# Re-timing the first half's value projection, the second normalisation pass and the depthwise-convolution strips in the slot schedule

A Trainium2 kernel in raw Bass, reviewed for correctness before it was run.

## The reference

~~~python
import numpy as np
import jax
import jax.numpy as jnp
def _softmax(x, axis=-1):
    return jax.nn.softmax(x, axis=axis)
def _gelu(x):
    return jax.nn.gelu(x, approximate=True)
def _silu(x):
    return jax.nn.silu(x)
def _sigmoid(x):
    return jax.nn.sigmoid(x)
def _layernorm(x, axis=-1, eps=1e-05):
    m = jnp.mean(x, axis=axis, keepdims=True)
    v = jnp.var(x, axis=axis, keepdims=True)
    return (x - m) / jnp.sqrt(v + eps)
def _scatter_add(tgt, idx, src, axis=0):
    return tgt.at[idx].add(src)
def _segment_sum(src, seg, n):
    return jax.ops.segment_sum(src, seg, n)
kernel_name = 'mk_conv_preact_d2_conv_nhwc384_r4_81de7d'
def setup_inputs(seed: int=0):
    np.random.seed(seed)
    _w = jnp.asarray
    def _rec_inputs():
        import jax
        import jax.numpy as jnp
        _gk = jax.random.key(seed)
        x = -0.0001476 + 0.9999 * jax.random.normal(jax.random.fold_in(_gk, 1), (32, 56, 56, 96), jnp.float32)
        return x
    x = _rec_inputs()
    def _L0_conv_setup():
        import jax, jax.numpy as jnp
        import numpy as np
        B, H, W, C = (32, 56, 56, 96)
        HEADS, K, PAD, STRIDE = (12, 3, 1, 2)
        KK = K * K
        key = jax.random.key(seed)
        ks = jax.random.split(key, 5)
        x = jax.random.normal(ks[0], (B, H, W, C), jnp.float32)
        W_v = jax.random.normal(ks[1], (C, C), jnp.float32) / np.float32(np.sqrt(C))
        W_a = jax.random.normal(ks[2], (C, KK * KK * HEADS), jnp.float32) / np.float32(np.sqrt(C))
        b_a = jnp.zeros((KK * KK * HEADS,), jnp.float32)
        W_o = jax.random.normal(ks[3], (C, C), jnp.float32) / np.float32(np.sqrt(C))
        b_o = jnp.zeros((C,), jnp.float32)
        return {'x': x, 'W_v': W_v, 'W_a': W_a, 'b_a': b_a, 'W_o': W_o, 'b_o': b_o}
    _L0_conv_all = _L0_conv_setup()
    _L0_conv_in = {k: v for k, v in _L0_conv_all.items() if k in ('W_v', 'W_a', 'b_a', 'W_o', 'b_o')}
    del _L0_conv_all
    def _L1_conv_setup():
        import jax, jax.numpy as jnp
        import numpy as np
        from jax import lax
        key = jax.random.key(seed)
        k1, k2 = jax.random.split(key)
        x = jax.random.normal(k1, (16, 28, 28, 96), dtype=jnp.float32)
        w = jax.random.normal(k2, (3, 3, 96, 1), dtype=jnp.float32)
        return {'x': x, 'w': w}
    _L1_conv_all = _L1_conv_setup()
    _L1_conv_in = {k: v for k, v in _L1_conv_all.items() if k in ('w',)}
    del _L1_conv_all
    return {'x': x, 'L0_conv_W_v': _L0_conv_in['W_v'], 'L0_conv_W_a': _L0_conv_in['W_a'], 'L0_conv_b_a': _L0_conv_in['b_a'], 'L0_conv_W_o': _L0_conv_in['W_o'], 'L0_conv_b_o': _L0_conv_in['b_o'], 'L1_conv_w': _L1_conv_in['w']}
def reference(x, L0_conv_W_v, L0_conv_W_a, L0_conv_b_a, L0_conv_W_o, L0_conv_b_o, L1_conv_w):
    import jax
    import jax.numpy as jnp
    def _L0_conv_ref(x, W_v, W_a, b_a, W_o, b_o):
        import jax, jax.numpy as jnp
        import numpy as np
        B, H, W, C = (32, 56, 56, 96)
        HEADS, K, PAD, STRIDE = (12, 3, 1, 2)
        KK = K * K
        b, hh, ww, c = x.shape
        hd = c // HEADS
        h, w = (-(-hh // STRIDE), -(-ww // STRIDE))
        scale = hd ** (-0.5)
        ii = (jnp.arange(h) * STRIDE)[:, None] + jnp.arange(K)
        jj = (jnp.arange(w) * STRIDE)[:, None] + jnp.arange(K)
        v = x @ W_v
        v_pad = jnp.pad(v, ((0, 0), (PAD, PAD), (PAD, PAD), (0, 0)))
        v_patch = v_pad[:, ii[:, :, None, None], jj[None, None, :, :], :]
        v_un = v_patch.transpose(0, 1, 3, 2, 4, 5).reshape(b, h * w, KK, HEADS, hd).transpose(0, 3, 1, 2, 4)
        x_pool = x.reshape(b, h, STRIDE, w, STRIDE, c).mean(axis=(2, 4))
        a = x_pool @ W_a + b_a
        a = a.reshape(b, h * w, HEADS, KK, KK).transpose(0, 2, 1, 3, 4)
        a = jax.nn.softmax(a * scale, axis=-1)
        out = jnp.einsum('bnpqk,bnpkd->bnpqd', a, v_un)
        out = out.transpose(0, 2, 3, 1, 4).reshape(b, h, w, K, K, c).transpose(0, 1, 3, 2, 4, 5)
        folded = jnp.zeros((b, hh + 2 * PAD, ww + 2 * PAD, c), x.dtype)
        folded = folded.at[:, ii[:, :, None, None], jj[None, None, :, :], :].add(out)
        y = folded[:, PAD:PAD + hh, PAD:PAD + ww, :]
        return y @ W_o + b_o
    def _L1_conv_ref(x, w):
        import jax, jax.numpy as jnp
        import numpy as np
        from jax import lax
        kh, kw, C, mult = w.shape
        w_clip = jnp.clip(w, -1.0, 1.0)
        binary_kernel = w_clip + lax.stop_gradient(jnp.sign(w_clip) - w_clip)
        k = binary_kernel.reshape(kh, kw, 1, C * mult)
        out = lax.conv_general_dilated(x, k, window_strides=(1, 1), padding='SAME', rhs_dilation=(1, 1), dimension_numbers=('NHWC', 'HWIO', 'NHWC'), feature_group_count=C)
        return out
    def _gn(v, G=32, eps=1e-05):
        B_, H_, W_, C_ = v.shape
        g = v.reshape(B_, H_, W_, G, C_ // G)
        m = jnp.mean(g, axis=(1, 2, 4), keepdims=True)
        s = jnp.var(g, axis=(1, 2, 4), keepdims=True)
        return ((g - m) / jnp.sqrt(s + eps)).reshape(v.shape)
    def _ln_c(v, eps=1e-06):
        m = jnp.mean(v, axis=-1, keepdims=True)
        s = jnp.var(v, axis=-1, keepdims=True)
        return (v - m) / jnp.sqrt(s + eps)
    def _ln_t(v, eps=1e-05):
        m = jnp.mean(v, axis=-1, keepdims=True)
        s = jnp.var(v, axis=-1, keepdims=True)
        return (v - m) / jnp.sqrt(s + eps)
    def _to_tokens(v):
        B_, H_, W_, C_ = v.shape
        return v.reshape(B_, H_ * W_, C_)
    def _from_tokens(t, like):
        return t.reshape(like.shape)
    x = x + _L0_conv_ref(_gn(x), L0_conv_W_v, L0_conv_W_a, L0_conv_b_a, L0_conv_W_o, L0_conv_b_o)
    x = x + _L1_conv_ref(_gn(x), L1_conv_w)
    return x
_drawn_inputs = setup_inputs
def setup_inputs(seed=0):
    import zlib
    import numpy as np
    out = dict(_drawn_inputs(seed))
    spreads = {'L0_conv_b_a': (0.0, 0.58), 'L0_conv_b_o': (0.0, 0.1)}
    factors = {}
    for name, (base, spread) in spreads.items():
        noise = np.random.default_rng([zlib.crc32(name.encode()), seed]).standard_normal(out[name].shape)
        drawn = base * np.exp(spread * noise) if base else spread * noise
        out[name] = jnp.asarray(drawn.astype(out[name].dtype))
    for name, factor in factors.items():
        out[name] = (out[name] * factor).astype(out[name].dtype)
    return out
~~~

## The kernel before

This version deadlocked:

~~~text
DeadlockException: Deadlock detected!
simulate(): machine quiescent with 36 timeline(s) still parked — deadlock:
  core 0 I-104: parked on SemWait { wait: SyncWait { sync_type: semaphore, id: 115, ant_name: Some("smooth_step"), wait_mode: sem_ge_imm, wait_value: Some(28), wait_reg: None }, receive_overhead_ns: 0 }
  core 0 I-1342: parked on SemWait { wait: SyncWait { sync_type: semaphore, id: 105, ant_name: Some("prod_ready"), wait_mode: sem_ge_imm, wait_value: Some(96), wait_reg: None }, receive_overhead_ns: 8 }
  core 0 I-1344: parked on DeviceAcquire { device: Engine { engine: Activation, component: WAIT_STAGE }, role: OTHER, parts: DeviceParts { mask: 65535, mode: 0 } }
  core 0 I-1346: parked on DeviceAcquire { device: Engine { engine: Activation, component: WAIT_STAGE }, role: OTHER, parts: DeviceParts { mask: 65535, mode: 0 } }
  core 0 I-1348: parked on DeviceAcquire { device: Engine { engine: Activation, component: WAIT_STAGE }, role: OTHER, parts: DeviceParts { mask: 65535, mode: 0 } }
  core 0 I-1350: parked on DeviceAcquire { device: Engine { engine: Activation, component: WAIT_STAGE }, role: OTHER, parts: DeviceParts { mask: 65535, mode: 0 } }
  core 0 I-1352: parked on DeviceAcquire { device: Engine { engine: Activation, component: WAIT_STAGE }, role: OTHER, parts: DeviceParts { mask: 65535, mode: 0 } }
  core 0 I-1354: parked on DeviceAcquire { device: Engine { engine: Activation, component: WAIT_STAGE }, role: OTHER, parts: DeviceParts { mask: 65535, mode: 0 } }
[cut]
~~~

~~~python
import concourse.bass as bass
from concourse import mybir
from contextlib import ExitStack
BATCH, SIDE, CH = 32, 56, 96
HEADS, DIM, TAPS = 12, 8, 3
GROUP = 3
WIN = SIDE // 2
GRID = WIN + 1
PIX = SIDE * SIDE
PAD_P = SIDE + 2
PAD_V = SIDE + 3
TP, TT = 112, PIX // 112
HALF = WIN // 2
UNIT = HALF * WIN
ROWS = (HALF + 1, HALF)
PIX0 = (0, SIDE // 2 - 1)
PIXN = (SIDE // 2 + 2, SIDE // 2 + 1)
V_ROWS = 2 * (HALF - 1) + 5
KK = TAPS * TAPS
QN = KK * HEADS
PN = TAPS * HEADS
SCALE = float(DIM) ** -0.5
AXIS = {
    0: [(0, [(0, 1, 0)]), (1, [(0, 1, 1)]), (2, [(0, 1, 2)])],
    1: [(0, [(0, 2, 0)]), (1, [(0, 2, 1)]), (2, [(0, 2, 2), (1, 0, 0)]), (3, [(1, 0, 1)]), (4, [(1, 0, 2)])],
}
CLASSES = [(1, 1), (1, 0), (0, 1), (0, 0)]
TERMS = [(c, rv, cv, [(r, cols[0], TAPS if len(cols) == 2 else cols[0][1]) for r in rows])
         for c, (pr, pc) in enumerate(CLASSES) for rv, rows in AXIS[pr] for cv, cols in AXIS[pc]]
SLOTS = len(TERMS) // 2
LAST = [max(n for n, t in enumerate(TERMS) if t[0] == c) // 2 for c in range(4)]
BODY = 2 * SLOTS
LAG = 3
PRODUCTS = 4
V_CUTS = ((0, 8, 16, 23, 30), (0, 8, 15, 22, 29))
PARTS = 2
STACKED = PARTS * (TAPS + 1) * HEADS
SELS = TAPS + 1
PART_UP = 4096.0
V, LOG, IN, OUT, GA, GB, CONV = "values", "logits", "in", "out", "mean", "variance", "conv"
MAX, SUM, INV = "maximum", "sum", "inverse"
SUB, MUL, LOW = "less the maximum", "times the inverse", "second part"
EXP, UP, HIGH = "exponential", "scaled up", "first part"
AT = {
    "not pre": (0, 8, 16, 28, 39, 51),
    V: ((27, 30, 33, 33), (62, 63, 65, 67)),
    LOG: ((19, 19, 21, 21, 21, 22, 22, 23, 23), (39, 39, 42, 43, 48, 48, 48, 51, 53)),
    IN: (5, 7, 7, 8, 9, 10, 10),
    OUT: (55, 56, 56, 57, 59, 59, 60),
    GA: (13, 3),
    GB: (17, 9),
    "gn scale": (15, 9),
    "squares": (13, 6),
    "pooled": (9, 34),
    "pool normed": (17, 37),
    MAX: ((24, 24, 27, 27), (56, 57, 57, 58)),
    SUB: ((26, 27, 28, 29, 30, 30, 32, 33, 34), (58, 59, 59, 62, 64, 64, 64, 65, 66)),
    EXP: ((33, 36, 37), (64, 65, 67)),
    SUM: ((36, 37, 38, 39), (70, 71, 73, 73)),
    INV: ((41, 43), (74, 75)),
    UP: ((42,), (76,)),
    MUL: ((44, 44, 45, 46, 47, 47, 48, 48, 49), (75, 76, 77, 78, 78, 79, 82, 83, 84)),
    HIGH: ((47, 48, 49), (81, 83, 86)),
    LOW: ((48, 49, 51, 51, 52, 52, 53, 54, 54), (81, 81, 84, 84, 85, 87, 88, 88, 88)),
    "normed": (18, 33),
    "start x1": 4,
    "start acc": 3,
    "halved": (11, 11, 12),
    "rest": (12, 13, 14),
    CONV: (15, 25, 28, 31, 34, 37, 40),
    "conv added": (18, 27, 30, 33, 36, 39, 42),
}
PRE = [g for g in range(BODY)
       if TERMS[2 * (g % SLOTS)][0] == TERMS[2 * (g % SLOTS) + 1][0] and g not in AT["not pre"]]
CUTS = (0, 19, 38, SIDE)
STRIPS, STRIP = 7, SIDE // 7
CONV_SLOTS = 2
def pieces(*kinds):
    return sorted([(at % BODY, at // BODY, kind, h, n) for kind in kinds for h in range(2)
                   for n, at in enumerate(AT[kind][h])], key=lambda p: p[0])
USES = sorted(pieces(V, LOG) + [(at, 0, kind, g, 0) for kind in (GA, GB) for g, at in enumerate(AT[kind])]
              + [(at, 0, kind, 0, n) for kind in (IN, OUT, CONV) for n, at in enumerate(AT[kind])],
              key=lambda p: p[0])
READS = [u for u in USES if u[2] != CONV]
assert not any(at < u[0] < at + CONV_SLOTS for at in AT[CONV] for u in USES)
SOFT = pieces(MAX, SUM, INV)
FINE = pieces(SUB, MUL, LOW)
SMOOTH = pieces(EXP, UP, HIGH)
def done(listed, home, *what):
    n = next(n for n, p in enumerate(listed) if p[2:] == what)
    return upto(len(listed), home + listed[n][1], n + 1)
def upto(per_body, i, n):
    return (i + 1) * per_body + n
def before_in_bank(n):
    if n >= 2:
        return n - 2, 0
    return max(m for m in range(len(USES)) if m % 2 == n), 1
def build_program(nc, x, W_v, W_a, b_a, W_o, b_o, w_conv, ident, group, select, out):
    F32, F16 = mybir.dt.float32, mybir.dt.float16
    ALU, ACT, AX = mybir.AluOpType, mybir.ActivationFunctionType, mybir.AxisListType
    ctx = ExitStack()
    with ctx:
        def sb(name, shape, dt=F32):
            return ctx.enter_context(nc.sbuf_tensor(name, shape, dt))
        def sem(name):
            return ctx.enter_context(nc.semaphore(name))
        idn = sb("idn", [TP, TP])
        grp = sb("grp", [CH, CH])
        sel = sb("sel", [STACKED, SELS, CH], F16)
        wv = sb("wv", [CH, CH])
        wo = sb("wo", [CH, CH])
        wa = sb("wa", [CH, KK, KK, HEADS])
        ba = sb("ba", [QN, KK])
        bo = sb("bo", [CH, 1])
        wc = sb("wc", [CH, KK])
        sg = sb("sg", [CH, KK])
        sg2 = sb("sg2", [CH, KK])
        half_neg = sb("half_neg", [CH, 1])
        eps = sb("eps", [CH, 1])
        quarter = sb("quarter", [CH, 1])
        dg = sb("dg", [CH, KK, CH], F16)
        tok_in = sb("tok_in", [TP, TT, CH])
        tok_out = sb("tok_out", [TP, 2, 4, CH])
        X0 = sb("X0", [CH, PIX])
        XN = sb("XN", [CH, PIXN[0], SIDE])
        X1 = sb("X1", [CH, SIDE, SIDE])
        ACC = sb("ACC", [CH, SIDE, SIDE])
        XP = [sb(f"XP{p}", [CH, PAD_P, PAD_P], F16) for p in range(PARTS)]
        VAL = [sb(f"VAL{h}", [CH, V_ROWS, PAD_V]) for h in range(2)]
        pc = sb("pc", [CH, PIXN[0], WIN])
        pooled = sb("pooled", [CH, ROWS[0], WIN])
        att = [sb(f"att{h}", [QN, KK, ROWS[h] * WIN]) for h in range(2)]
        top = [sb(f"top{h}", [QN, ROWS[h] * WIN]) for h in range(2)]
        parts = [sb(f"part{p}", [QN, KK, ROWS[0], GRID], F16) for p in range(PARTS)]
        stack = [sb(f"stack{h}", [STACKED, TAPS, KK, HALF + 1, GRID], F16) for h in range(2)]
        prod = sb("prod", [CH, PRODUCTS, 2, UNIT])
        sums = sb("sums", [CH, 2, 8])
        squares = sb("squares", [CH, 2, 2])
        spill = sb("spill", [CH, 8])
        nmean = sb("nmean", [CH, 2])
        gvar = sb("gvar", [CH, 2])
        gve = sb("gve", [CH, 2])
        rstd = sb("rstd", [CH, 2])
        rstd_4 = sb("rstd_4", [CH, 1])
        shift = sb("shift", [CH, 1])
        bc = [ctx.enter_context(nc.psum_tensor(f"bc{b}", [128, 2, 512], F32)) for b in range(2)]
        acc = [ctx.enter_context(nc.psum_tensor(f"acc{b}", [128, 512], F32)) for b in range(2)]
        side = [ctx.enter_context(nc.psum_tensor(f"side{b}", [128, 512], F32)) for b in range(2)]
        weights_in = sem("weights_in")
        weights_up = sem("weights_up")
        pads_zero = sem("pads_zero")
        rims_zero = sem("rims_zero")
        bcast_full = sem("bcast_full")
        prod_ready = sem("prod_ready")
        summed = sem("summed")
        y_added = sem("y_added")
        side_full = sem("side_full")
        side_read = sem("side_read")
        xn_ready = sem("xn_ready")
        pool_step = sem("pool_step")
        pool_normed = sem("pool_normed")
        soft_step = sem("soft_step")
        fine_step = sem("fine_step")
        smooth_step = sem("smooth_step")
        pre_added = sem("pre_added")
        stacked = [sem(f"stacked{h}") for h in range(2)]
        gn_square = sem("gn_square")
        gn_scale = sem("gn_scale")
        acc_init = sem("acc_init")
        x1_init = sem("x1_init")
        halved = sem("halved")
        rest_ready = sem("rest_ready")
        conv_added = sem("conv_added")
        x_in = sem("x_in")
        y_out = [sem(f"y_out{b}") for b in range(2)]
        N_W = 8 + KK
        N_UP = 8 + KK
        N_PADS = 3 + 2 + PARTS
        RESTACK = 16 * 4 * PARTS * TAPS // 2
        x_v = x.rearrange("b h w c -> b (h w) c").rearrange("b (p t) c -> b p t c", t=TT)
        out_v = out.rearrange("b h w c -> b (h w) c").rearrange("b (p t) c -> b p t c", t=TT)
        X0t = X0[:, :].rearrange("c (p t) -> c t p", t=TT)
        ACCf = ACC[:, :, :].rearrange("c h w -> c (h w)")
        ACCt = ACCf.rearrange("c (p t) -> c t p", t=TT)
        X0i = X0[:, :].rearrange("c (h w) -> c h w", w=SIDE)
        wa_in = X1[:, :, :].rearrange("c h w -> c (h w)")[:, 0:KK * QN]
        sel_in = ACCf[0:STACKED, 0:SELS * CH].rearrange("r (s c) -> r s c", c=CH)
        def a4(h):
            return att[h][:, :, :].rearrange("r k (i j) -> r k i j", j=WIN)
        def use_on(use, s1, s2, cv):
            _, late, kind, which, _ = use
            if kind in (OUT, CONV) or (kind in (GA, GB) and which == 1):
                return cv
            return s2 if late else s1
        def chunks(kind, g):
            return (8 if g else 7) if kind == GA else (1 if g else 2)
        def store_no(i, k):
            return 16 * ((4 - k % 2) * (i - 1) + k // 2 + 1)
        def until(eng, sm, value):
            if not isinstance(value, int) or value > 0:
                eng.wait_ge(sm, value)
        def skip(eng, sm, n=1):
            eng.drain().then_inc(sm, n)
        def steps(eng, body):
            body(-1, True, False, False)
            body(0, True, True, False)
            with eng.Fori(1, BATCH - 1) as i:
                body(i, True, True, True)
            body(BATCH - 1, False, True, True)
            body(BATCH, False, False, True)
        block = ctx.enter_context(nc.Block())
        @block.sync
        def _(sp):
            for dst, src in ((idn[:, :], ident), (grp[:, :], group), (wv[:, :], W_v), (wo[:, :], W_o),
                             (bo[:, :], b_o.rearrange("(c o) -> c o", o=1)),
                             (wa_in, W_a)):
                sp.dma_start(dst, src).then_inc(weights_in, 16)
            sp.dma_start(sel_in, select).then_inc(weights_in, 16)
            ba_v = b_a.rearrange("(n q k) -> q n k", n=HEADS, q=KK)
            for q in range(KK):
                sp.dma_start(ba[q * HEADS:(q + 1) * HEADS, :], ba_v[q]).then_inc(weights_in, 16)
            sp.dma_start(wc[:, :], w_conv).then_inc(weights_in, 16)
            for b in range(2):
                sp.sem_inc(y_out[b], 16)
            def restack(home, h):
                for p, (sm, listed, last) in enumerate(((smooth_step, SMOOTH, (HIGH, h, 2)),
                                                        (fine_step, FINE, (LOW, h, KK - 1)))):
                    until(sp, sm, done(listed, home, *last))
                    for q in range(TAPS):
                        sp.dma_start(stack[h][p * PN:(p + 1) * PN, q, :, 0:ROWS[h], :],
                                     parts[p][q * PN:(q + 1) * PN, :, 0:ROWS[h], :]).then_inc(stacked[h], 16)
                        row = PARTS * PN + p * HEADS
                        n = ROWS[h] * GRID - 1
                        sp.dma_start(
                            stack[h][row:row + HEADS, q].rearrange("r (a b) i j -> r a b (i j)", b=TAPS)[:, :, 2, 0:n],
                            parts[p][q * PN:q * PN + HEADS].rearrange("r (a b) i j -> r a b (i j)", b=TAPS)[:, :, 0, 1:n + 1],
                        ).then_inc(stacked[h], 16)
            def body(i, s1, s2, cv):
                if s1:
                    until(sp, side_full, done(USES, i - 1, IN, 0, 6))
                    sp.dma_start(tok_in[:, :, :], x_v[i + 1]).then_inc(x_in, 16)
                if not s2 and not cv:
                    sp.wait_ge(rims_zero, 2)
                if s2:
                    restack(i - 1, 1)
                if s1:
                    restack(i, 0)
            steps(sp, body)
            for b in range(2):
                sp.wait_ge(y_out[b], store_no(BATCH + 1, b))
        @block.gpsimd
        def _(pool):
            nc.gpsimd.memset(half_neg[:, :], -0.5).then_inc(pads_zero, 1)
            nc.gpsimd.memset(quarter[:, :], 0.25).then_inc(pads_zero, 1)
            nc.gpsimd.memset(eps[:, :], 1e-5).then_inc(pads_zero, 1)
            for h in range(2):
                nc.gpsimd.memset(VAL[h][:, :, :], 0.0).then_inc(pads_zero, 1)
            for p in range(PARTS):
                nc.gpsimd.memset(parts[p][:, :, :, :], 0.0).then_inc(pads_zero, 1)
            pool.wait_ge(pads_zero, N_PADS)
            pool.wait_ge(weights_up, N_UP)
            def pooling(i, h):
                n = 0 if h == 0 else 2
                until(pool, side_read, done(READS, i, IN, 0, 6))
                until(pool, pool_step, upto(4, i, n))
                r0 = 2 * (HALF if h else 0)
                nr = 2 * min(ROWS[h], WIN)
                xv = X0i[:, r0:r0 + nr, :].rearrange("c r (w two) -> c r w two", two=2)
                nc.gpsimd.tensor_tensor(pc[:, 0:nr, :], xv[:, :, :, 0], xv[:, :, :, 1],
                                        ALU.add).then_inc(pool_step, 1)
                until(pool, pool_step, upto(4, i, n + 1))
                until(pool, side_full, done(USES, i if h else i - 1, LOG, 1 - h, KK - 1))
                pv = pc[:, 0:nr, :].rearrange("c (r two) w -> c r two w", two=2)
                nc.gpsimd.tensor_tensor(pooled[:, 0:ROWS[h], :], pv[:, :, 0, :], pv[:, :, 1, :],
                                        ALU.add).then_inc(pool_step, 1)
            def fine(home, what, h, k):
                if what == SUB:
                    if k == 0:
                        until(pool, soft_step, done(SOFT, home, MAX, h, 3))
                    nc.gpsimd.tensor_tensor(att[h][:, k, :], att[h][:, k, :], top[h][:, :],
                                            ALU.subtract).then_inc(fine_step, 1)
                elif what == MUL:
                    if k == 0:
                        until(pool, smooth_step, done(SMOOTH, home, UP, h, 0))
                    nc.gpsimd.tensor_tensor(att[h][:, k, :], att[h][:, k, :], top[h][:, :],
                                            ALU.mult).then_inc(fine_step, 1)
                else:
                    until(pool, smooth_step, done(SMOOTH, home, HIGH, h, k // 3))
                    low, high = (parts[p][:, k, 0:ROWS[h], 0:WIN] for p in (1, 0))
                    nc.gpsimd.tensor_tensor(low, a4(h)[:, k], high,
                                            ALU.subtract).then_inc(fine_step, 1)
            def pre_add(i, g):
                until(pool, prod_ready, upto(BODY, i, g + 1))
                p = prod[:, g % PRODUCTS, :, :]
                nc.gpsimd.tensor_tensor(p[:, 0, :], p[:, 0, :], p[:, 1, :], ALU.add).then_inc(pre_added, 1)
            def norm_scale(i, g):
                n = 0 if g else 2
                c = slice(g, g + 1)
                until(pool, side_read, done(READS, i, GB, g, 0))
                nc.gpsimd.tensor_tensor(gve[:, c], eps[:, :], gvar[:, c], ALU.subtract).then_inc(gn_scale, 1)
                until(pool, gn_scale, upto(6, i, n + 1))
                nc.gpsimd.tensor_tensor(rstd[:, c], gve[:, c], half_neg[:, :], ALU.pow).then_inc(gn_scale, 1)
                if not g:
                    until(pool, gn_scale, upto(6, i, n + 2))
                    nc.gpsimd.tensor_tensor(shift[:, :], nmean[:, c], rstd[:, c], ALU.mult).then_inc(gn_scale, 1)
                    nc.gpsimd.tensor_tensor(rstd_4[:, :], rstd[:, c], quarter[:, :], ALU.mult).then_inc(gn_scale, 1)
            def body(i, s1, s2, cv):
                for g in range(BODY):
                    h, s = divmod(g, SLOTS)
                    if g in PRE:
                        if s2:
                            pre_add(i, g)
                        elif g == PRE[0]:
                            skip(pool, pre_added, len(PRE))
                    for at, late, *what in FINE:
                        if at == g:
                            if s2 if late else s1:
                                fine(i - late, *what)
                            else:
                                skip(pool, fine_step)
                    for at, do, sm, n, which in ((AT["gn scale"][1], lambda: norm_scale(i, 1), gn_scale, 2, cv),
                                                 (AT["gn scale"][0], lambda: norm_scale(i, 0), gn_scale, 4, s1),
                                                 (AT["pooled"][0], lambda: pooling(i, 0), pool_step, 2, s1),
                                                 (AT["pooled"][1], lambda: pooling(i, 1), pool_step, 2, s1)):
                        if at == g:
                            if which:
                                do()
                            else:
                                skip(pool, sm, n)
            steps(pool, body)
        @block.scalar
        def _(act):
            act.wait_ge(weights_in, 16 * N_W)
            def read_use(i, n, late, kind, which, k):
                bank = side[n % 2]
                until(act, side_full, upto(len(USES), i, n + 1))
                if kind == V:
                    h = which
                    r0, r1 = V_CUTS[h][k], V_CUTS[h][k + 1]
                    if k == 0:
                        until(act, prod_ready, upto(BODY, i - late, BODY if h else SLOTS))
                    top_row = 1 - h
                    ins = nc.scalar.activation(
                        VAL[h][:, top_row + r0:top_row + r1, 1:1 + SIDE],
                        bank[0:CH, 0:(r1 - r0) * SIDE].rearrange("c (r w) -> c r w", w=SIDE), ACT.Identity)
                elif kind == LOG:
                    h, cols = which, ROWS[which] * WIN
                    until(act, fine_step, done(FINE, i - 1, LOW, h, k))
                    ins = nc.scalar.activation(att[h][:, k, :], bank[0:QN, 0:cols],
                                               ACT.Identity, bias=ba[:, k:k + 1])
                elif kind == IN:
                    if k == 0:
                        until(act, x1_init, upto(1, i, 1))
                        until(act, pool_step, upto(4, i, 0))
                    ins = nc.scalar.activation(X0t[:, 4 * k:4 * k + 4, :],
                                               bank[0:CH, 0:4 * TP].rearrange("c (t p) -> c t p", t=4), ACT.Identity,
                                               accum_out=sums[:, 0, k:k + 1])
                elif kind == OUT:
                    act.wait_ge(y_out[k % 2], store_no(i, k))
                    ins = nc.scalar.activation(tok_out[:, k % 2, :, :],
                                               bank[0:TP, 0:4 * CH].rearrange("p (t c) -> p t c", t=4), ACT.Identity)
                else:
                    g = which
                    n_in = chunks(kind, g)
                    ins = nc.scalar.activation(spill[:, 0:n_in], bank[0:CH, 0:n_in], ACT.Identity,
                                               accum_out=(nmean if kind == GA else gvar)[:, g:g + 1])
                ins.then_inc(side_read, 1)
            def store(i, k):
                until(act, side_read, done(READS, i, OUT, 0, k))
                act.dma_start(out_v[i - 1, :, 4 * k:4 * k + 4, :], tok_out[:, k % 2, :, :]).then_inc(y_out[k % 2], 16)
            def smooth(home, what, h, n):
                if what == EXP:
                    a = att[h][:, 3 * n:3 * n + 3, :]
                    until(act, fine_step, done(FINE, home, SUB, h, 3 * n + 2))
                    ins = nc.scalar.activation(a, a, ACT.Exp, scale=SCALE)
                elif what == UP:
                    until(act, soft_step, done(SOFT, home, INV, h, 1))
                    ins = nc.scalar.activation(top[h][:, :], top[h][:, :], ACT.Identity, scale=PART_UP)
                else:
                    until(act, fine_step, done(FINE, home, MUL, h, 3 * n + 2))
                    if n == 0:
                        until(act, stacked[1 - h], RESTACK * (home + 1 + h))
                        until(act, bcast_full, upto(BODY, home, BODY if h else SLOTS))
                    ins = nc.scalar.activation(parts[0][:, 3 * n:3 * n + 3, 0:ROWS[h], 0:WIN], a4(h)[:, 3 * n:3 * n + 3],
                                               ACT.Identity)
                ins.then_inc(smooth_step, 1)
            def normed(i, h):
                if h == 0:
                    until(act, gn_scale, upto(6, i, 6))
                until(act, side_read, done(READS, i if h else i - 1, V, 1 - h, 3))
                rows = slice(PIX0[h], PIX0[h] + PIXN[h])
                nc.scalar.activation(XN[:, 0:PIXN[h], :], X0i[:, rows, :], ACT.Identity,
                                     bias=shift[:, 0:1], scale=rstd[:, 0:1]).then_inc(xn_ready, 1)
            def pool_norm(i, h):
                until(act, gn_scale, upto(6, i, 6))
                until(act, pool_step, upto(4, i, 2 * h + 2))
                p = pooled[:, 0:ROWS[h], :]
                nc.scalar.activation(p, p, ACT.Identity, bias=shift[:, 0:1],
                                     scale=rstd_4[:, :]).then_inc(pool_normed, 1)
            def start_acc(i):
                until(act, side_read, done(READS, i, GA, 1, 0))
                nc.scalar.activation(ACC[:, :, :], X1[:, :, :], ACT.Identity,
                                     bias=nmean[:, 1:2]).then_inc(acc_init, 1)
            def square_1(i):
                until(act, acc_init, upto(1, i, 1))
                until(act, side_full, done(USES, i - 1, CONV, 0, STRIPS - 1))
                nc.scalar.activation(XP[1][:, 1:1 + SIDE, 1:1 + SIDE], ACC[:, :, :], ACT.Square,
                                     accum_out=squares[:, 1, 0:1]).then_inc(gn_square, 1)
            def square_0(i, n):
                if n == 0:
                    until(act, side_read, done(READS, i, GA, 0, 0))
                    until(act, side_read, done(READS, i - 1, V, 1, 3))
                else:
                    until(act, gn_square, upto(3, i, 2))
                rows = slice(n * WIN, (n + 1) * WIN)
                nc.scalar.activation(XN[:, 0:WIN, :], X0i[:, rows, :], ACT.Square, bias=nmean[:, 0:1],
                                     accum_out=squares[:, 0, n:n + 1]).then_inc(gn_square, 1)
            def start_x1(i):
                until(act, acc_init, upto(1, i, 1))
                until(act, side_read, done(READS, i - 1, IN, 0, 6))
                nc.scalar.activation(X1[:, :, :], X0i, ACT.Identity, bias=bo[:, 0:1]).then_inc(x1_init, 1)
            def half(i, part):
                if part == 0:
                    until(act, gn_scale, upto(6, i, 2))
                r0, r1 = CUTS[part], CUTS[part + 1]
                nc.scalar.activation(XP[0][:, 1 + r0:1 + r1, 1:1 + SIDE], ACC[:, r0:r1, :], ACT.Identity,
                                     scale=rstd[:, 1:2]).then_inc(halved, 1)
            def body(i, s1, s2, cv):
                more = [(at, smooth, (i - late, *what), smooth_step, s2 if late else s1) for at, late, *what in SMOOTH]
                more += [(AT["squares"][0], square_0, (i, n), gn_square, s1) for n in range(2)]
                more += [(AT["start acc"], start_acc, (i,), acc_init, cv), (AT["start x1"], start_x1, (i,), x1_init, s2),
                        (AT["squares"][1], square_1, (i,), gn_square, cv),
                         *((at, half, (i, n), halved, cv) for n, at in enumerate(AT["halved"])),
                         *((AT["pool normed"][h], pool_norm, (i, h), pool_normed, s1) for h in range(2))]
                more += [(AT["normed"][h], normed, (i, h), xn_ready, s1) for h in range(2)]
                for g in range(BODY):
                    if g == AT[V][0][0] and not s2 and not cv:
                        act.wait_ge(pads_zero, N_PADS)
                    for n, use in enumerate(USES):
                        if use[0] == g and use[2] != CONV:
                            if use_on(use, s1, s2, cv):
                                read_use(i, n, *use[1:])
                            else:
                                skip(act, side_read)
                            if use[2] == OUT and cv:
                                store(i, use[4])
                    for at, do, what, sm, on in more:
                        if at == g:
                            if on:
                                do(*what)
                            else:
                                skip(act, sm)
            steps(act, body)
        @block.vector
        def _(dve):
            dve.wait_ge(weights_in, 16 * N_W)
            nc.vector.tensor_copy(wa[:, :, :, :], wa_in.rearrange("c (n q k) -> c k q n", n=HEADS, q=KK)).then_inc(
                weights_up, 1)
            nc.vector.tensor_copy(sel[:, :, :], sel_in).then_inc(weights_up, 1)
            nc.vector.tensor_scalar(wc[:, :], wc[:, :], -1.0, 1.0, ALU.max, ALU.min).then_inc(weights_up, 1)
            dve.wait_ge(weights_up, 3)
            nc.vector.tensor_scalar(sg[:, :], wc[:, :], 0.0, None, ALU.is_gt).then_inc(weights_up, 1)
            nc.vector.tensor_scalar(sg2[:, :], wc[:, :], 0.0, None, ALU.is_lt).then_inc(weights_up, 1)
            dve.wait_ge(weights_up, 5)
            nc.vector.tensor_tensor(sg[:, :], sg[:, :], sg2[:, :], ALU.subtract).then_inc(weights_up, 1)
            dve.wait_ge(weights_up, 6)
            nc.vector.tensor_tensor(sg[:, :], sg[:, :], wc[:, :], ALU.subtract).then_inc(weights_up, 1)
            dve.wait_ge(weights_up, 7)
            nc.vector.tensor_tensor(sg[:, :], sg[:, :], wc[:, :], ALU.add).then_inc(weights_up, 1)
            for h in range(2):
                nc.vector.memset(stack[h][:, :, :, :, :], 0.0).then_inc(rims_zero, 1)
            for p in range(PARTS):
                nc.vector.memset(XP[p][:, :, :], 0.0).then_inc(rims_zero, 1)
            dve.wait_ge(weights_up, 8)
            for t in range(KK):
                nc.vector.tensor_scalar(dg[:, t, :], idn[0:CH, 0:CH], sg[:, t:t + 1], None, ALU.mult).then_inc(
                    weights_up, 1)
            def product(i, g):
                h, s = divmod(g, SLOTS)
                if s == 0:
                    until(dve, side_read, done(READS, i - 1, V, h, 3))
                (_, r0, c0, _), (_, r1, c1, _) = TERMS[2 * s:2 * s + 2]
                v0 = VAL[h][:, r0:r0 + 2 * HALF - 1:2, c0:c0 + 2 * WIN - 1:2]
                v = bass.AP(v0.tensor, v0.offset, [v0.ap[0], [(r1 - r0) * PAD_V + c1 - c0, 2], *v0.ap[1:]])
                until(dve, bcast_full, upto(BODY, i, g + 1))
                until(dve, summed, upto(BODY, i, g + 1 - PRODUCTS))
                b = bc[g % 2][0:CH, :, 0:UNIT].rearrange("c a (i j) -> c a i j", j=WIN)
                nc.vector.tensor_tensor(prod[:, g % PRODUCTS, :, :].rearrange("c a (i j) -> c a i j", j=WIN),
                                        b, v, ALU.mult).then_inc(prod_ready, 1)
            def add_class(i, h, c):
                until(dve, summed, upto(BODY, i, h * SLOTS + LAST[c] + 1))
                if h == 0 and c == 0:
                    until(dve, x1_init, upto(1, i, 1))
                    until(dve, side_full, done(USES, i, GA, 1, 0))
                pr, pq = CLASSES[c]
                r0 = 2 * HALF * h + pr
                xv = X1[:, r0:r0 + 2 * HALF - 1:2, pq:pq + 2 * WIN - 1:2]
                n = 4 * h + c
                nc.vector.scalar_tensor_tensor(xv, acc[c % 2][0:CH, 0:UNIT].rearrange("c (i j) -> c i j", j=WIN), 0.0,
                                               xv, ALU.add, ALU.add, accum_out=sums[:, 1, n:n + 1]).then_inc(y_added, 1)
            def soft(home, what, h, n):
                w = ROWS[h] * WIN
                c = slice(n * w // 4, (n + 1) * w // 4)
                by_window = att[h][:, :, :].rearrange("r k n -> r n k")
                if what == MAX:
                    if n == 0:
                        until(dve, side_read, done(READS, home, LOG, h, KK - 1))
                        until(dve, fine_step, done(FINE, home - 1, MUL, h, KK - 1))
                    ins = nc.vector.tensor_reduce(top[h][:, c], by_window[:, c, :], AX.X, ALU.max)
                elif what == SUM:
                    if n == 0:
                        until(dve, smooth_step, done(SMOOTH, home, EXP, h, 2))
                    ins = nc.vector.tensor_reduce(top[h][:, c], by_window[:, c, :], AX.X, ALU.add)
                else:
                    c = slice(n * w // 2, (n + 1) * w // 2)
                    until(dve, soft_step, done(SOFT, home, SUM, h, 2 * n + 1))
                    ins = nc.vector.reciprocal(top[h][:, c], top[h][:, c])
                ins.then_inc(soft_step, 1)
            def rest(i, part):
                until(dve, halved, upto(3, i, part + 1))
                if part == 0:
                    until(dve, gn_square, upto(3, i, 1))
                r0, r1 = CUTS[part], CUTS[part + 1]
                nc.vector.scalar_tensor_tensor(XP[1][:, 1 + r0:1 + r1, 1:1 + SIDE], ACC[:, r0:r1, :], rstd[:, 1:2],
                                               XP[0][:, 1 + r0:1 + r1, 1:1 + SIDE], ALU.mult,
                                               ALU.subtract).then_inc(rest_ready, 1)
            def add_conv(i, k):
                n = next(n for n, u in enumerate(USES) if u[2] == CONV and u[4] == k)
                until(dve, side_full, upto(len(USES), i, n + 1))
                a = ACC[:, k * STRIP:(k + 1) * STRIP, :].rearrange("c h w -> c (h w)")
                nc.vector.scalar_tensor_tensor(a, side[n % 2][0:CH, 0:STRIP * SIDE], nmean[:, 1:2], a, ALU.subtract,
                                               ALU.add).then_inc(conv_added, 1)
            add_at = {min(LAST[c] + LAG + 1, SLOTS - 1): c for c in range(3)}
            def body(i, s1, s2, cv):
                plan = [(at, soft, (i - late, *what), soft_step, s2 if late else s1) for at, late, *what in SOFT]
                plan += [(at, rest, (i, n), rest_ready, cv) for n, at in enumerate(AT["rest"])]
                plan += [(at, add_conv, (i, n), conv_added, cv) for n, at in enumerate(AT["conv added"])]
                for g in range(BODY):
                    h, s = divmod(g, SLOTS)
                    if s2:
                        product(i, g)
                    elif s == 0 and s1:
                        skip(dve, prod_ready, SLOTS)
                        skip(dve, y_added, 4)
                    if s2 and s in add_at:
                        add_class(i, h, add_at[s])
                    if s == LAG - 1 and (s2 if h else cv):
                        add_class(i if h else i - 1, 1 - h, 3)
                    for at, do, what, sm, on in plan:
                        if at == g:
                            if on:
                                do(*what)
                            else:
                                skip(dve, sm)
            steps(dve, body)
        @block.tensor
        def _(pe):
            pe.wait_ge(weights_in, 16 * N_W)
            pe.wait_ge(weights_up, N_UP)
            pe.wait_ge(rims_zero, 4)
            def fill_use(i, n, late, kind, which, k):
                bank = side[n % 2]
                m, ago = before_in_bank(n)
                if USES[m][2] == CONV:
                    until(pe, conv_added, upto(STRIPS, i - ago, USES[m][4] + 1))
                else:
                    until(pe, side_read, done(READS, i - ago - USES[m][1], *USES[m][2:]))
                if kind == CONV:
                    conv(i, n, k, 0)
                    return
                if kind == V:
                    h = which
                    r0, r1 = V_CUTS[h][k], V_CUTS[h][k + 1]
                    if k == 0:
                        until(pe, xn_ready, upto(2, i - late, h + 1))
                    last = nc.tensor.matmul(bank[0:CH, 0:(r1 - r0) * SIDE], wv[:, :], XN[:, r0:r1, :],
                                            start=True, stop=True)
                elif kind == LOG:
                    h = which
                    if k == 0:
                        until(pe, pool_normed, upto(2, i, h + 1))
                    last = nc.tensor.matmul(bank[0:QN, 0:ROWS[h] * WIN], wa[:, k, :, :],
                                            pooled[:, 0:ROWS[h], :], start=True, stop=True)
                elif kind == IN:
                    if k == 0:
                        until(pe, x_in, 16 * (i + 2))
                    for t in range(4):
                        last = nc.tensor.transpose(bank[0:CH, t * TP:(t + 1) * TP], tok_in[:, 4 * k + t, :], idn[:, :])
                elif kind == OUT:
                    if k == 0:
                        until(pe, conv_added, upto(STRIPS, i, STRIPS))
                    for t in range(4):
                        last = nc.tensor.transpose(bank[0:TP, t * CH:(t + 1) * CH], ACCt[:, 4 * k + t, :],
                                                   idn[0:CH, 0:CH])
                else:
                    g = which
                    if kind == GB:
                        until(pe, gn_square, upto(3, i, 1 if g else 3))
                    elif g:
                        until(pe, y_added, upto(8, i, 0))
                    else:
                        until(pe, side_read, done(READS, i, IN, 0, 6))
                    src = (sums if kind == GA else squares)[:, g, 0:chunks(kind, g)]
                    last = nc.tensor.matmul(bank[0:CH, 0:chunks(kind, g)], grp[:, :], src, start=True, stop=True)
                last.then_inc(side_full, 1)
            def conv(i, n, k, turn):
                steps_of = [(t, p) for p in range(PARTS) for t in range(KK)]
                per = len(steps_of) // CONV_SLOTS
                if turn == 0:
                    last_row = min((k + 1) * STRIP, SIDE - 1)
                    until(pe, rest_ready, upto(3, i, next(c for c in range(3) if last_row < CUTS[c + 1]) + 1))
                for m in range(turn * per, (turn + 1) * per):
                    t, p = steps_of[m]
                    ty, tx = divmod(t, TAPS)
                    r = k * STRIP + ty
                    ins = nc.tensor.matmul(side[n % 2][0:CH, 0:STRIP * SIDE], dg[:, t, :],
                                           XP[p][:, r:r + STRIP, tx:tx + SIDE], start=m == 0,
                                           stop=m == len(steps_of) - 1)
                if turn == CONV_SLOTS - 1:
                    ins.then_inc(side_full, 1)
            def broadcast(i, g):
                h, s = divmod(g, SLOTS)
                if s == 0:
                    until(pe, stacked[h], RESTACK * (i + 1))
                until(pe, prod_ready, upto(BODY, i, g - 1))
                for a in range(2):
                    _, _, _, who = TERMS[2 * s + a]
                    for n, ((si, qi, ki), (sj, qj, kj), which) in enumerate(who):
                        last = nc.tensor.matmul(
                            bc[g % 2][0:CH, a, 0:UNIT], sel[:, which, :],
                            stack[h][:, qi, ki * TAPS + kj, si:si + HALF, sj:sj + WIN],
                            start=(n == 0), stop=(n == len(who) - 1))
                last.then_inc(bcast_full, 1)
            def add_up(i, g):
                h, s = divmod(g, SLOTS)
                if g in PRE:
                    until(pe, pre_added, upto(len(PRE), i, PRE.index(g) + 1))
                else:
                    until(pe, prod_ready, upto(BODY, i, g + 1))
                for a in range(1 if g in PRE else 2):
                    t = 2 * s + a
                    c = TERMS[t][0]
                    first = t == 0 or TERMS[t - 1][0] != c
                    if first:
                        until(pe, y_added, upto(8, i, 4 * h + c - 1))
                    last = nc.tensor.matmul(acc[c % 2][0:CH, 0:UNIT], wo[:, :], prod[:, g % PRODUCTS, a, :],
                                            start=first, stop=s == LAST[c] and (
                                                g in PRE or t == 2 * s + 1 or TERMS[t + 1][0] != c))
                last.then_inc(summed, 1)
            def body(i, s1, s2, cv):
                for g in range(BODY):
                    h, s = divmod(g, SLOTS)
                    if s2:
                        broadcast(i, g)
                        if g >= LAG:
                            add_up(i, g - LAG)
                    elif s1 and s == 0:
                        skip(pe, bcast_full, SLOTS)
                        skip(pe, summed, SLOTS)
                    if g < LAG and cv:
                        add_up(i - 1, BODY + g - LAG)
                    for n, use in enumerate(USES):
                        if use[0] == g:
                            if use_on(use, s1, s2, cv):
                                fill_use(i, n, *use[1:])
                            else:
                                skip(pe, side_full)
                        elif use[2] == CONV and use[0] < g < use[0] + CONV_SLOTS and cv:
                            conv(i, n, use[4], g - use[0])
            steps(pe, body)
_INS = ["x", "L0_conv_W_v", "L0_conv_W_a", "L0_conv_b_a", "L0_conv_W_o", "L0_conv_b_o", "L1_conv_w"]
def kernel(**inputs):
    import numpy as np
    from concourse import bacc
    from concourse.bass_utils import run_bass_kernel_spmd
    ident = np.eye(TP, dtype=np.float32)
    chan = np.arange(CH)
    group = np.where(chan[:, None] // GROUP == chan[None, :] // GROUP, np.float32(-1.0 / (GROUP * PIX)), np.float32(0.0))
    row = np.arange(STACKED)
    shifted = row >= PARTS * PN
    head = row % HEADS == chan[:, None] // DIM
    column = np.where(shifted, TAPS, row // HEADS % TAPS)
    fed = [column == q for q in range(TAPS)] + [(column == TAPS - 1) | shifted]
    select = np.ascontiguousarray((np.stack(fed)[:, None, :] & head[None]).transpose(2, 0, 1)) * np.float32(1 / PART_UP)
    nc = bacc.Bacc("TRN2", target_bir_lowering=False, num_devices=1)
    arrays, args = {}, []
    for name in _INS:
        arrays["in_" + name] = np.ascontiguousarray(inputs[name])
    arrays["in_L1_conv_w"] = np.ascontiguousarray(np.asarray(inputs["L1_conv_w"]).reshape(KK, CH).T)
    arrays["ident"], arrays["group"], arrays["select"] = ident, group, select
    for name, a in arrays.items():
        args.append(nc.dram_tensor(name, a.shape, mybir.dt.from_np(a.dtype), kind="ExternalInput").ap())
    args.append(nc.dram_tensor("out", (BATCH, SIDE, SIDE, CH), mybir.dt.float32, kind="ExternalOutput").ap())
    build_program(nc, *args)
    r = run_bass_kernel_spmd(nc, [arrays], core_ids=[0])
    return r.results[0]["out"]
~~~

## The change

The kernel runs a three-stage software pipeline over 32 images. Each engine but SP walks 64 slots per body, and the `AT` table says in which slot each side job is issued. The change moves the half-0 value projections to slots 32, 33, 33 and 36, after the last product that reads `VAL[0]`, and moves the second `normed` to slot 36 behind them. Convolution strips 1 to 6 and their additions move earlier, into the freed slots, so the two `side` banks stay busy. All semaphore thresholds are derived from the table, so no other line has to change.

~~~diff
--- before.py
+++ after.py
@@ -42,9 +42,9 @@
 SUB, MUL, LOW = "less the maximum", "times the inverse", "second part"
 EXP, UP, HIGH = "exponential", "scaled up", "first part"
 AT = {
     "not pre": (0, 8, 16, 28, 39, 51),
-    V: ((27, 30, 33, 33), (62, 63, 65, 67)),
+    V: ((32, 33, 33, 36), (62, 63, 65, 67)),
     LOG: ((19, 19, 21, 21, 21, 22, 22, 23, 23), (39, 39, 42, 43, 48, 48, 48, 51, 53)),
     IN: (5, 7, 7, 8, 9, 10, 10),
     OUT: (55, 56, 56, 57, 59, 59, 60),
     GA: (13, 3),
@@ -61,15 +61,15 @@
     UP: ((42,), (76,)),
     MUL: ((44, 44, 45, 46, 47, 47, 48, 48, 49), (75, 76, 77, 78, 78, 79, 82, 83, 84)),
     HIGH: ((47, 48, 49), (81, 83, 86)),
     LOW: ((48, 49, 51, 51, 52, 52, 53, 54, 54), (81, 81, 84, 84, 85, 87, 88, 88, 88)),
-    "normed": (18, 33),
+    "normed": (18, 36),
     "start x1": 4,
     "start acc": 3,
     "halved": (11, 11, 12),
     "rest": (12, 13, 14),
-    CONV: (15, 25, 28, 31, 34, 37, 40),
-    "conv added": (18, 27, 30, 33, 36, 39, 42),
+    CONV: (15, 24, 26, 28, 30, 34, 37),
+    "conv added": (18, 26, 28, 30, 32, 37, 39),
 }
 PRE = [g for g in range(BODY)
        if TERMS[2 * (g % SLOTS)][0] == TERMS[2 * (g % SLOTS) + 1][0] and g not in AT["not pre"]]
 CUTS = (0, 19, 38, SIDE)
~~~

## The check

The check is the build for the chip, then a run in the instruction-level simulator with its race detector on. The run must end, and the outputs must be finite and agree with the reference within bounds. The ways it can end:

A. it passes
B. a data race: two accesses to the same memory (SBUF, PSUM or DRAM) that nothing orders, a PSUM bank conflict among them
C. a semaphore race: a wait that different increments can meet, or an increment or clear that is not ordered with a wait and can change what the wait sees
D. deadlock or hang: instructions wait on each other for ever, whether the build finds the cycle, the simulator stops, or the run times out
E. NaN or inf turns up in an output or on the way
F. wrong values: finite, but they differ from the reference by more than the check allows
G. a read of memory that was never written or still holds another tile's data, or an access out of bounds
H. the build refuses the kernel: no space, an operand or instruction that the hardware rules do not allow, or a check of the builder such as low-precision accumulation
I. the chip stops the program with an error

## The review, before the run

**Derived sizes.** There are 64 terms, so `SLOTS` is 32 and `BODY` is 64. `USES` has 51 entries per body, of which 44 are in `READS`. The builder assertion needs slots 16, 25, 27, 29, 31, 35 and 38 free of uses, and they are.

**The old stall.** V0k0 sat in slot 27. ACT waits there for `prod_ready` 96 in body 0, which is product 31. PE needed that read before filling V0k1 in slot 30, so broadcast 31 was never issued. With V0k0 in slot 32, PE has already issued broadcasts 31 and 32. Product 31 also needs `summed` through add_up 27, which PE issues in slot 30. That cycle is gone.

**New bank order.** The sequence by index is CONV1 23, CONV2 24, CONV3 25, CONV4 26, V0k0 27, V0k1 28, V0k2 29, CONV5 30, V0k3 31, CONV6 32, LOG1k0 33. Each fill waits for the reader of index n-2:
- CONV1 and CONV2 (slots 24, 26) wait for LOG0k7 and LOG0k8, read in ACT slot 23.
- CONV3 (28) waits for `conv_added` 2 from DVE slot 26, and CONV4 (30) for 3 from DVE 28.
- V0k0 (32) waits for 4 from DVE 30, and V0k1 (33) for 5 from DVE 32. DVE 32 needs broadcast 32 and add_up 28, both earlier on PE.
- V0k2 (33) waits for V0k0's read in ACT 32.
- CONV5 (34) and V0k3 (36) wait for reads in ACT 33.
- LOG1k0 (39) waits for ACT 36, and LOG1k1 (39) for `conv_added` 7 from DVE 39.

**Least trusted place: CONV6 in PE slot 37.** It waits for `conv_added` 6, which DVE also issues in slot 37, behind `SUM` in slots 36 and 37. `SUM` n=0 waits for EXP0 piece 2 in ACT slot 37. ACT gets there after reading V0k3, filled in PE slot 36, and EXP needs SUB0k8 from Pool slot 34. DVE's product 37 needs broadcast 37 and add_up 33, both issued before CONV6 blocks. Nothing in the chain needs PE past that point, so it resolves.

**Other forward-looking waits.**
- Pool slot 15 waits for GB0, read in ACT 17. PE reaches slot 17 with `pre_added` 12 only.
- Pool slot 9 waits for IN6 in slot 10. PE needs only pre-add 7 for that.
- ACT 42 waits for INV0 in DVE 43, and ACT 62 for product 63. PE fills reach both slots without those reads.

**XN reuse.** `normed(i, 1)` now shares slot 36 with the V0k3 read. Uses are emitted before `more`, and it waits on `done(READS, i, V, 0, 3)`. V1's fill in slot 62 waits for `xn_ready`.

**VAL and pads.** The `pads_zero` wait follows `AT[V][0][0]` to slot 32, ahead of the first `VAL` write. In body -1 no earlier ACT operation touches `VAL` or `parts`, since HIGH1 is skipped there and HIGH0 is at 47.

**ACC and XP.** A strip's fill waits for the `rest` part covering its last halo row, so `add_conv` cannot overtake a read of `ACC`. `square_1` waits for the previous body's last strip before overwriting `XP[1]`. `nmean[:, 1]` is replaced only after PE has waited for all seven additions.

**PSUM.** `bc` takes four banks, `acc` two and `side` two, eight in all. The PSUM page of the Trainium skill says cross-engine access to one bank and quadrant must be synchronised. The n-2 waits do that for `side`.

**Counts.** `weights_in` gets 17 DMAs, `weights_up` 17 increments, and a restack 12 DMAs, or 192. Inactive stages use `skip`, so edge bodies keep the totals: `y_added` ends at 264, as body 32 expects. Final `y_out` waits match 4 and 3 stores per image plus the initial 16.

**Space and numerics.** Shapes and allocations are unchanged, and the earlier version built. The arithmetic is untouched: softmax weights scaled by 4096 and split into two fp16 parts, and rims zeroed. The fold parity matches the reference.

Chances: A 89%, B 3%, C 1%, D 4%, E 0.5%, F 1.5%, G 0.5%, H 0.3%, I 0.2%.

Forecast: A

## The result

The version failed with a data race.

~~~text
PsumBankConflict: PSUM bank conflict (core 0): PE WRITE(side0) and the earlier DVE READ(side0) both use PSUM bank 6, partitions 0-31, and nothing orders them: the earlier instruction is DVE instruction #3237 and engine PE is only synchronized with DVE instructions through #3236. Two engines may not access one 2048-byte PSUM bank within the same 32-partition quadrant at the same time, reads included and whether or not their bytes overlap (here partitions 0-95 on DVE and 0-95 on PE): the bank is one single-ported RAM per partition and the hardware does not arbitrate. On trn2 the NEFF runs to completion and NRT reports TRAINIUM_NC_ERROR_TYPE_PSUM_COLLISION (NRT_EXEC_COMPLETED_WITH_ERR, code 1004), a colliding read can return corrupted data and a colliding Activation or DVE write is mostly dropped; measured for every pairing of a PE write, an Activation read or write and a DVE read or write in one block, clean across quadrants and across banks. Order the two with a semaphore wait, or put them on different banks. (neuron-cc's scheduler fences such pairs, in a pass concourse does not run; Tile serializes the accesses to each PSUM bank.)
Prior Instruction I-3049 : DVE TensorScalarPtr wait:S[side_full]>=1659 out=[dt.float32@ACC_set+1792:[[3136, 96], [1, 448]]] in=[dt.float32@side0_set:[[512, 96], [1, 448]], dt.float32@nmean_set+1:[[2, 96], [1, 1]], dt.float32@ACC_set+1792:[[3136, 96], [1, 448]]] op0=AluOpType.subtract reverse0=False op1=AluOpType.add reverse1=False apply_transpose=False is_tensor_scalar_addr=False is_scalar_tensor_tensor=True is_tensor_tensor_scan=False negate_second_output=False  update:S[conv_added]++1
Current Instruction I-5150 :  PE Matmult wait:S[rest_ready]>=99 out=[dt.float32@side0_set:[[512, 96], [1, 448]]] in=[dt.float16@XP0_set+2320:[[3364, 96], [58, 8], [1, 56]], dt.float16@dg_set:[[864, 96], [1, 96]]] start_tensor_calc=True stop_tensor_calc=False tile_size=(128, 128) tile_position=(0, 0) 
~~~

## The repair

A later version passed the same check. Against the failing version:

~~~diff
--- before.py
+++ after.py
@@ -91,10 +91,10 @@
     return upto(len(listed), home + listed[n][1], n + 1)
 def upto(per_body, i, n):
     return (i + 1) * per_body + n
-def before_in_bank(n):
-    if n >= 2:
-        return n - 2, 0
-    return max(m for m in range(len(USES)) if m % 2 == n), 1
+def before_in_bank(n, conv):
+    of = [m for m, u in enumerate(USES) if m % 2 == n % 2 and (u[2] == CONV) == conv]
+    now = [m for m in of if m < n]
+    return (now[-1], 0) if now else (of[-1], 1)
 def build_program(nc, x, W_v, W_a, b_a, W_o, b_o, w_conv, ident, group, select, out):
     F32, F16 = mybir.dt.float32, mybir.dt.float16
     ALU, ACT, AX = mybir.AluOpType, mybir.ActivationFunctionType, mybir.AxisListType
@@ -560,11 +560,10 @@
             pe.wait_ge(rims_zero, 4)
             def fill_use(i, n, late, kind, which, k):
                 bank = side[n % 2]
-                m, ago = before_in_bank(n)
-                if USES[m][2] == CONV:
-                    until(pe, conv_added, upto(STRIPS, i - ago, USES[m][4] + 1))
-                else:
-                    until(pe, side_read, done(READS, i - ago - USES[m][1], *USES[m][2:]))
+                m, ago = before_in_bank(n, True)
+                until(pe, conv_added, upto(STRIPS, i - ago, USES[m][4] + 1))
+                m, ago = before_in_bank(n, False)
+                until(pe, side_read, done(READS, i - ago - USES[m][1], *USES[m][2:]))
                 if kind == CONV:
                     conv(i, n, k, 0)
                     return
~~~

## Why

**The two accesses.** The DVE instruction writes `ACC` from element 1792, which is row 32, so it is `add_conv` for strip 4. It waits for `side_full` 1659 = 32·51 + 27, so it is use 26 of body 31. The PE matmul reads `XP0` from element 2320 = 40·58, row 40, so it is the first tap of strip 5. Its wait, `rest_ready` 99 = 32·3 + 3, is also body 31. Strip 5 is use 30. Both uses are even and fall on `side[n % 2]`, bank `side0`.

**What should order them.** `before_in_bank` returns `n - 2, 0`, and the bank wait in `fill_use` covers only that one use's reader. On `side0` the changed table gives this order:

- use 26, strip 4 (slot 30), read by DVE;
- use 28, V0 piece 1 (slot 33), read by ACT;
- use 30, strip 5 (slot 34).

With all stages on, the fill of use 28 waits for `conv_added` strip 4, and strip 5 then follows on PE in program order. So the order between strips 4 and 5 is carried by the V0 fill.

**Where it breaks.** `body(BATCH - 1, False, True, True)` has `s1` false and `cv` true. V0 belongs to `s1`, so PE runs `skip(pe, side_full)` and ACT runs `skip(act, side_read)`. Both are a drain and an increment, with no bank wait. Strip 5 still waits for use 28's `side_read`, 32·44 + 24 = 1432. ACT's skip supplies that count without any knowledge of strip 4's addition.

**Why one instruction short.** In PE slot 34 the latest tie to DVE is broadcast 34, which waits for `upto(BODY, i, g - 1)`, so for products up to the one in slot 32. In DVE slot 32 the body issues that product and then `add_conv` 4. This fits "only synchronized with DVE instructions through #3236", with the read being #3237.

Bodies 1 to 30 order this pair because the V0 fill is real. Bodies -1 and 0 have no convolution. By the same count body 32, which has no broadcasts at all, leaves strip 5 unordered with strip 4's addition. It also leaves strip 2 (use 24) unordered with strip 0's addition (use 12), because only skipped logits lie between them on `side0`. Neither was run to.

The single-predecessor rule is older than the change. In the earlier table, strip 5 behind V0 piece 3 has the same gap in body 32, but that version deadlocked first (not run that far).

**The repair.** `before_in_bank(n, conv)` finds the nearest earlier use of the bank separately among convolution strips and among the rest. `fill_use` now waits for both: `conv_added` for the first and `side_read` for the second. For use 30 in body 31 the first is use 26, so PE waits for `conv_added` 32·7 + 5 = 229, which strip 4's own addition completes.

A skip of the other kind can no longer hide a reader. Each of the two reading engines has its own in-order counter, and its nearest use covers all of its older ones. This is a real cure and not a silenced check. Both hunks are needed, and no shown line is unrelated. The `AT` table is unchanged by the repair, so the new slots were not wrong in themselves.

**Not settled.** The run stops at the first conflict, so the body-32 races are counted from the code only. Whether the two accesses overlap in time, and what values would result, is not shown.

## On a chip

Harm is possible: nothing keeps PE from writing `side0` while DVE reads it, and the PSUM page of the Trainium skill states that such an overlap raises a collision error, completes with status 1004 and mostly gives the reader wrong data. If PE wrote wholly before the read, strip 4 of that image would take strip 5's partial sums instead. Whether the timing on a chip makes them meet is not shown.

## The review in hindsight

The review worked out the right chain and then used it for bodies in which part of it is missing. It wrote "Each fill waits for the reader of index n-2", "V0k1 (33) for 5 from DVE 32" and "CONV5 (34) and V0k3 (36) wait for reads in ACT 33". Together these say that strip 5 is safe from strip 4's addition only through the V0k1 fill.

It then closed the bank with "The n-2 waits do that for `side`". It closed the edge bodies with "Inactive stages use `skip`, so edge bodies keep the totals". The unchecked assumption was that a skip that keeps the counts also keeps the order.

Three lines show otherwise before any run. `eng.drain().then_inc(sm, n)` has no bank wait. `use_on` sends V0 to `s1` and CONV to `cv`. `body(BATCH - 1, False, True, True)` turns off the first and keeps the second. Walking uses 26, 28 and 30 under those flags leaves strip 5's bank wait to be met by ACT's skip. The broadcast's tie to DVE then stops at the product issued just before `add_conv` 4.

Most of the effort went into deadlock in the full body, and the least-trusted place was named as CONV6. B was given 3%.

## What to carry to other kernels

Where a buffer's reuse is ordered through a chain of neighbouring uses, check every prologue and epilogue body in which a middle use is switched off: a skip that only drains its own engine and increments preserves counts and drops the waits the real use made. If several engines read one bank, check that each new writer waits for the latest reader on each engine, through a count which that engine raises in the order of its reads, and not just for the latest use. After reordering a schedule table, redo this for the bodies where only some stages run, since an incidental tie such as a broadcast's wait can fall one instruction short.
